# Causal masking of the transposed attention scores moved from TensorE to a bitwise keep on GpSimd, with the GpSimd tail work interleaved into the step order

A Trainium2 kernel in raw Bass, reviewed for correctness before it was run.

## The reference

~~~python
import numpy as np
import jax
import jax.numpy as jnp
def _softmax(x, axis=-1):
    return jax.nn.softmax(x, axis=axis)
def _gelu(x):
    return jax.nn.gelu(x, approximate=True)
def _silu(x):
    return jax.nn.silu(x)
def _sigmoid(x):
    return jax.nn.sigmoid(x)
def _layernorm(x, axis=-1, eps=1e-05):
    m = jnp.mean(x, axis=axis, keepdims=True)
    v = jnp.var(x, axis=axis, keepdims=True)
    return (x - m) / jnp.sqrt(v + eps)
def _scatter_add(tgt, idx, src, axis=0):
    return tgt.at[idx].add(src)
def _segment_sum(src, seg, n):
    return jax.ops.segment_sum(src, seg, n)
kernel_name = 'mk_macaron_d2_jaxref_r4_fb6e44'
def setup_inputs(seed: int=0):
    np.random.seed(seed)
    _w = jnp.asarray
    def _L0_attn_setup():
        import jax, jax.numpy as jnp
        import numpy as np
        N_HEAD = 16
        L_PARAM = 2
        def _build_sets(T, Lp):
            sets = []
            L = 2 ** Lp
            while L <= T:
                for i in range(T // L):
                    sets.append((i * L, (i + 1) * L - 1))
                L *= 2
            return np.asarray(sets, dtype=np.int32)
        def _get_slice(x_cum, l_idx, r_idx):
            r = x_cum[:, :, r_idx, :]
            l = x_cum[:, :, l_idx - 1, :] * (l_idx >= 1)[None, None, :, None]
            return r - l
        key = jax.random.key(seed)
        k1, k2, k3 = jax.random.split(key, 3)
        B, T, C = (2, 512, 256)
        x = jax.random.normal(k1, (B, T, C), dtype=jnp.float32)
        W_attn = jax.random.normal(k2, (3 * C, C), dtype=jnp.float32) * 0.02
        W_proj = jax.random.normal(k3, (C, C), dtype=jnp.float32) * 0.02
        return {'x': x, 'W_attn': W_attn, 'W_proj': W_proj}
    _L0_attn_in = _L0_attn_setup()
    def _L0_ffn_setup():
        import jax, jax.numpy as jnp
        import numpy as np
        INT4_QMAX = 7.0
        def simulate_quantize_int4(w):
            scale = jnp.max(jnp.abs(w)) / INT4_QMAX
            q = jnp.clip(jnp.round(w / scale), -8.0, 7.0)
            return q * scale
        key = jax.random.key(seed)
        k_x, k_w, k_bias, k_a, k_b = jax.random.split(key, 5)
        d_in, features, rank = (256, 256, 16)
        x = jax.random.normal(k_x, (4, 2048, d_in), dtype=jnp.float32)
        kernel = jax.random.normal(k_w, (d_in, features), dtype=jnp.float32)
        bias = jax.random.normal(k_bias, (features,), dtype=jnp.float32)
        a = jax.random.normal(k_a, (d_in, rank), dtype=jnp.float32) * (1.0 / np.sqrt(d_in))
        b = jax.random.normal(k_b, (rank, features), dtype=jnp.float32) * 0.01
        return {'x': x, 'kernel': kernel, 'bias': bias, 'a': a, 'b': b}
    _L0_ffn_in = _L0_ffn_setup()
    def _L1_attn_setup():
        import jax, jax.numpy as jnp
        import numpy as np
        DIM = 256
        B, N = (8, 1024)
        EPS = 1e-06
        key = jax.random.key(seed)
        k1, k2, k3, k4 = jax.random.split(key, 4)
        x = jax.random.normal(k1, (B, N, DIM), dtype=jnp.float32)
        s = 1.0 / np.sqrt(DIM)
        W_qkv = jax.random.uniform(k2, (3 * DIM, DIM), jnp.float32, -s, s)
        W_out = jax.random.uniform(k3, (DIM, DIM), jnp.float32, -s, s)
        b_out = jax.random.uniform(k4, (DIM,), jnp.float32, -s, s)
        return {'x': x, 'W_qkv': W_qkv, 'W_out': W_out, 'b_out': b_out}
    _L1_attn_in = _L1_attn_setup()
    def _L1_ffn_setup():
        import jax, jax.numpy as jnp
        import numpy as np
        E, G, TOPK = (32, 16, 2)
        HID, INTER, A_INTER = (256, 512, 128)
        CAP_FACTOR = 1.25
        SCALE = 0.05
        def _stats(x):
            mean = x.mean(-1, keepdims=True)
            std = jnp.std(x, axis=-1, keepdims=True, ddof=1)
            mn = x.min(-1, keepdims=True)
            mx = x.max(-1, keepdims=True)
            l2 = jnp.linalg.norm(x, axis=-1, keepdims=True)
            sp = (jnp.abs(x) < 1e-06).astype(x.dtype).mean(-1, keepdims=True)
            return jnp.concatenate([mean, std, mn, mx, l2, sp], -1)
        key = jax.random.key(seed)
        ks = jax.random.split(key, 8)
        B, N = (4, 256)
        s = lambda k, shape, sc: jax.random.normal(k, shape, jnp.float32) * sc
        return {'x': jax.random.normal(ks[0], (B, N, HID), jnp.float32), 'r1_w': s(ks[1], (HID // 2, HID + 6), 0.02), 'r1_b': jnp.zeros((HID // 2,), jnp.float32), 'r2_w': s(ks[2], (E, HID // 2), 0.02), 'w_up': s(ks[3], (E, 2 * INTER, HID), 0.02), 'w_down': s(ks[4], (E, HID, INTER), 0.02), 'a_up': s(ks[5], (G, 2 * A_INTER, HID), 0.02), 'a_down': s(ks[6], (G, HID, A_INTER), 0.02)}
    _L1_ffn_in = _L1_ffn_setup()
    _d = {'L0_attn_x': _L0_attn_in['x'], 'L0_attn_W_attn': _L0_attn_in['W_attn'], 'L0_attn_W_proj': _L0_attn_in['W_proj'], 'L0_ffn_kernel': _L0_ffn_in['kernel'], 'L0_ffn_bias': _L0_ffn_in['bias'], 'L0_ffn_a': _L0_ffn_in['a'], 'L0_ffn_b': _L0_ffn_in['b'], 'L1_attn_W_qkv': _L1_attn_in['W_qkv'], 'L1_attn_W_out': _L1_attn_in['W_out'], 'L1_attn_b_out': _L1_attn_in['b_out'], 'L1_ffn_r1_w': _L1_ffn_in['r1_w'], 'L1_ffn_r1_b': _L1_ffn_in['r1_b'], 'L1_ffn_r2_w': _L1_ffn_in['r2_w'], 'L1_ffn_w_up': _L1_ffn_in['w_up'], 'L1_ffn_w_down': _L1_ffn_in['w_down'], 'L1_ffn_a_up': _L1_ffn_in['a_up'], 'L1_ffn_a_down': _L1_ffn_in['a_down']}
    _x0 = _d['L0_attn_x']
    _d['L0_attn_x'] = jax.random.normal(jax.random.fold_in(jax.random.key(seed), 1), (4, 1024, 256), dtype=_x0.dtype)
    del _x0
    return _d
def reference(L0_attn_x, L0_attn_W_attn, L0_attn_W_proj, L0_ffn_kernel, L0_ffn_bias, L0_ffn_a, L0_ffn_b, L1_attn_W_qkv, L1_attn_W_out, L1_attn_b_out, L1_ffn_r1_w, L1_ffn_r1_b, L1_ffn_r2_w, L1_ffn_w_up, L1_ffn_w_down, L1_ffn_a_up, L1_ffn_a_down):
    def _L0_attn_ref(x, W_attn, W_proj):
        import jax, jax.numpy as jnp
        import numpy as np
        N_HEAD = 16
        L_PARAM = 2
        def _build_sets(T, Lp):
            sets = []
            L = 2 ** Lp
            while L <= T:
                for i in range(T // L):
                    sets.append((i * L, (i + 1) * L - 1))
                L *= 2
            return np.asarray(sets, dtype=np.int32)
        def _get_slice(x_cum, l_idx, r_idx):
            r = x_cum[:, :, r_idx, :]
            l = x_cum[:, :, l_idx - 1, :] * (l_idx >= 1)[None, None, :, None]
            return r - l
        B, T, C = x.shape
        nh, hs = (N_HEAD, C // N_HEAD)
        scale = 1.0 / np.sqrt(hs).astype(np.float32)
        qkv = x @ W_attn.T
        q, k, v = jnp.split(qkv, 3, axis=2)
        q = q.reshape(B, T, nh, hs).transpose(0, 2, 1, 3)
        k = k.reshape(B, T, nh, hs).transpose(0, 2, 1, 3)
        v = v.reshape(B, T, nh, hs).transpose(0, 2, 1, 3)
        k_cum = jnp.cumsum(k, axis=2)
        v_cum = jnp.cumsum(v, axis=2)
        sets = _build_sets(T, L_PARAM)
        l_idx = jnp.asarray(sets[:, 0])
        r_idx = jnp.asarray(sets[:, 1])
        K = _get_slice(k_cum, l_idx, r_idx)
        V = _get_slice(v_cum, l_idx, r_idx)
        t = jnp.arange(T)
        mask = t[:, None] >= r_idx[None, :]
        att_logits = jnp.einsum('bhtd,bhsd->bhts', q, K) * scale
        att_logits = jnp.where(mask[None, None], att_logits, -jnp.inf)
        Lmin = 2 ** L_PARAM
        tail_len = t % Lmin + 1
        l_tail = t - tail_len + 1
        K_tail = _get_slice(k_cum, l_tail, t)
        V_tail = _get_slice(v_cum, l_tail, t)
        att_tail = jnp.sum(q * K_tail, axis=-1) * scale
        logits = jnp.concatenate([att_logits, att_tail[..., None]], axis=-1)
        att = jax.nn.softmax(logits, axis=-1)
        out = jnp.einsum('bhts,bhsd->bhtd', att[..., :-1], V) + att[..., -1:] * V_tail
        out = out.transpose(0, 2, 1, 3).reshape(B, T, C)
        return out @ W_proj.T
    def _L0_ffn_ref(x, kernel, bias, a, b):
        import jax, jax.numpy as jnp
        import numpy as np
        INT4_QMAX = 7.0
        def simulate_quantize_int4(w):
            scale = jnp.max(jnp.abs(w)) / INT4_QMAX
            q = jnp.clip(jnp.round(w / scale), -8.0, 7.0)
            return q * scale
        w = simulate_quantize_int4(kernel)
        y = jnp.einsum('bsd,df->bsf', x, w) + bias
        lora = jnp.einsum('bsr,rf->bsf', jnp.einsum('bsd,dr->bsr', x, a), b)
        return y + lora
    def _L1_attn_ref(x, W_qkv, W_out, b_out):
        import jax, jax.numpy as jnp
        import numpy as np
        DIM = 256
        B, N = (8, 1024)
        EPS = 1e-06
        qkv = jnp.einsum('bnd,ed->bne', x, W_qkv)
        q, k, v = jnp.split(qkv, 3, axis=-1)
        q = jax.nn.relu(q) + EPS
        k = jax.nn.relu(k) + EPS
        kv = jnp.einsum('bnd,bne->bde', k, v)
        z = 1.0 / (jnp.einsum('bnd,bd->bn', q, k.sum(axis=1)) + EPS)
        attn = jnp.einsum('bnd,bde,bn->bne', q, kv, z)
        return jnp.einsum('bne,fe->bnf', attn, W_out) + b_out
    def _L1_ffn_ref(x, r1_w, r1_b, r2_w, w_up, w_down, a_up, a_down):
        import jax, jax.numpy as jnp
        import numpy as np
        E, G, TOPK = (32, 16, 2)
        HID, INTER, A_INTER = (256, 512, 128)
        CAP_FACTOR = 1.25
        SCALE = 0.05
        def _stats(x):
            mean = x.mean(-1, keepdims=True)
            std = jnp.std(x, axis=-1, keepdims=True, ddof=1)
            mn = x.min(-1, keepdims=True)
            mx = x.max(-1, keepdims=True)
            l2 = jnp.linalg.norm(x, axis=-1, keepdims=True)
            sp = (jnp.abs(x) < 1e-06).astype(x.dtype).mean(-1, keepdims=True)
            return jnp.concatenate([mean, std, mn, mx, l2, sp], -1)
        B, N, C = x.shape
        xf = x.reshape(-1, C)
        T = xf.shape[0]
        cap = int(CAP_FACTOR * T / E)
        ri = jnp.concatenate([xf, _stats(xf)], -1)
        h = jax.nn.gelu(ri @ r1_w.T + r1_b, approximate=False)
        probs = jax.nn.softmax(h @ r2_w.T, -1)
        topp, topi = jax.lax.top_k(probs, TOPK)
        wnorm = topp / topp.sum(-1, keepdims=True)
        eids = jnp.arange(E)
        hit = topi[..., None] == eids
        routed = hit.any(1)
        Wc = jnp.where(hit, wnorm[..., None], 0.0).sum(1)
        score = jnp.where(routed, probs, -jnp.inf)
        idx = jnp.argsort(-score, axis=0)[:cap].T
        valid = jnp.take_along_axis(routed.T, idx, 1)
        w = jnp.take_along_axis(Wc.T, idx, 1) * valid
        xe = xf[idx]
        up = jnp.einsum('eci,eji->ecj', xe, w_up)
        gate, upv = jnp.split(up, 2, axis=-1)
        hact = jax.nn.silu(gate) * upv
        ye = jnp.einsum('ecj,eoj->eco', hact, w_down)
        out = jnp.zeros((T, C), xf.dtype).at[idx.reshape(-1)].add((w[..., None] * ye).reshape(-1, C))
        Wmask = jnp.zeros((T, E), xf.dtype).at[idx, eids[:, None]].add(w)
        gw = SCALE * Wmask.reshape(T, G, E // G).sum(-1)
        aup = jnp.einsum('tc,gjc->tgj', xf, a_up)
        ag, av = jnp.split(aup, 2, axis=-1)
        ah = jax.nn.silu(ag) * av
        ay = jnp.einsum('tgj,goj->tgo', ah, a_down)
        out = out + jnp.einsum('tg,tgo->to', gw, ay)
        return out.reshape(B, N, C)
    x = L0_attn_x
    x = x + 0.5 * _L0_ffn_ref(_layernorm(x, axis=-1), L0_ffn_kernel, L0_ffn_bias, L0_ffn_a, L0_ffn_b)
    x = x + _L0_attn_ref(_layernorm(x, axis=-1), L0_attn_W_attn, L0_attn_W_proj)
    x = x + 0.5 * _L0_ffn_ref(_layernorm(x, axis=-1), L0_ffn_kernel, L0_ffn_bias, L0_ffn_a, L0_ffn_b)
    x = x + 0.5 * _L1_ffn_ref(_layernorm(x, axis=-1), L1_ffn_r1_w, L1_ffn_r1_b, L1_ffn_r2_w, L1_ffn_w_up, L1_ffn_w_down, L1_ffn_a_up, L1_ffn_a_down)
    x = x + _L1_attn_ref(_layernorm(x, axis=-1), L1_attn_W_qkv, L1_attn_W_out, L1_attn_b_out)
    x = x + 0.5 * _L1_ffn_ref(_layernorm(x, axis=-1), L1_ffn_r1_w, L1_ffn_r1_b, L1_ffn_r2_w, L1_ffn_w_up, L1_ffn_w_down, L1_ffn_a_up, L1_ffn_a_down)
    return x
_drawn_inputs = setup_inputs
def setup_inputs(seed=0):
    import zlib
    import numpy as np
    out = dict(_drawn_inputs(seed))
    spreads = {'L1_ffn_r1_b': (0.0, 0.8)}
    factors = {'L0_ffn_a': 8.0,
     'L0_ffn_b': 8.0,
     'L1_attn_W_qkv': 8.0,
     'L1_attn_W_out': 8.0,
     'L1_attn_b_out': 8.0,
     'L1_ffn_r1_w': 8.0,
     'L1_ffn_r2_w': 8.0,
     'L1_ffn_w_up': 8.0,
     'L1_ffn_w_down': 8.0,
     'L1_ffn_a_up': 8.0,
     'L1_ffn_a_down': 8.0}
    for name, (base, spread) in spreads.items():
        noise = np.random.default_rng([zlib.crc32(name.encode()), seed]).standard_normal(out[name].shape)
        drawn = base * np.exp(spread * noise) if base else spread * noise
        out[name] = jnp.asarray(drawn.astype(out[name].dtype))
    for name, factor in factors.items():
        out[name] = (out[name] * factor).astype(out[name].dtype)
    return out
~~~

## The kernel before

This version passed the check below.

Parts that the change does not touch are left out, as marked.

~~~python
import itertools
from contextlib import ExitStack
import concourse.bass as bass
from concourse import mybir
ALU = mybir.AluOpType
ACT = mybir.ActivationFunctionType
F32 = mybir.dt.float32
BF16 = mybir.dt.bfloat16
I32 = mybir.dt.int32
AX_X = mybir.AxisListType.X
RMAX = bass.bass_isa.ReduceOp.max
P = 128
BATCH, SEQ, C = 4, 1024, 256
TOKENS = BATCH * SEQ
TILES = TOKENS // P
CC = C // P
GT = 4
GROUP = GT * P
GROUPS = TILES // GT
LN_EPS = 1e-5
class Shared:
    pass
class Stage:
    def __init__(self, nc, name):
        self.nc, self.name, self.ctx, self.sems = nc, name, ExitStack(), []
    def sb(self, name, shape, dt=F32):
        return self.ctx.enter_context(self.nc.sbuf_tensor(f"{self.name}_{name}", shape, dt))
    def sem(self, name):
        self.sems.append(self.nc.alloc_semaphore(name=f"{self.name}_{name}"))
# ... lines 30 to 47 left out
def setup(nc, s, w_dram, b_dram, a_dram, lora_b_dram, x_dram):
    st = Stage(nc, "setup")
    sb, sem = st.sb, st.sem
    RANK = a_dram.shape[0]
# ... lines 52 to 65 left out
    with nc.Block(no_gpsimd_drain=True) as block:
        @block.sync
        def _(sp):
            sp.dma_start(w[:], w_dram.rearrange("(k p) f -> p k f", p=P)).then_inc(w_in, 16)
            sp.dma_start(aT[:], a_dram).then_inc(lora_in, 16)
            sp.dma_start(lb[:], lora_b_dram).then_inc(lora_in, 16)
            sp.dma_start(bias_raw[:], b_dram.rearrange("(o c) -> o c", o=1).broadcast_to([P, C])).then_inc(lora_in, 16)
            for g in range(GROUPS):
                sp.dma_start(s.x[:, GT * g:GT * g + GT, :], x_view[g]).then_inc(x_in[g], 16)
# ... lines 75 to 91 left out
        def _(v):
# ... lines 93 to 96 left out
            v.wait_ge(ident_made, 1)
            nc.vector.tensor_copy(s.identb[:], s.ident[:]).then_inc(ident_bf, 1)
            for g in range(GROUPS):
                v.wait_ge(x_in[g], 16)
# ... lines 101 to 144 left out
def ffn(nc, s, name):
# ... lines 146 to 151 left out
    TURNS = GROUPS // 2
    with nc.Block(no_gpsimd_drain=True) as block:
        @block.gpsimd
        def _(pool):
            pool.wait_ge(var_made, 1)
            rstd_of(nc, s).then_inc(rstd_made, 1)
            with pool.Fori(0, TURNS) as i:
                for b in range(2):
                    pool.wait_ge(normed, 2 * i + b + 1)
                    xg = s.x[:, bass.ds((2 * i + b) * GT, GT), :]
                    nc.gpsimd.tensor_tensor(xg, xg, s.ffn_bias[:].rearrange("p (o c) -> p o c", o=1)
                                            .broadcast_to([P, GT, C]), ALU.add).then_inc(biased, 1)
        @block.vector
        def _(v):
# ... lines 166 to 188 left out
        def _(pe):
            def turn(g, b, first=False):
                pe.wait_ge(normed, g + 1)
                if not first:
                    pe.wait_ge(copied, g - 1)
                transpose_group(nc, s, 2 * b, xn[:, b]).then_inc(turned, 1)
            def multiply(g, b, first=False):
                pe.wait_ge(copied, g + 1)
                if not first:
# ... lines 198 to 217 left out
        def _(act):
            def copy(g, b, first=False):
                act.wait_ge(turned, g + 1)
                if not first:
# ... lines 222 to 229 left out
def alloc_shared(nc, s):
    s.x = nc.alloc_sbuf_tensor("x_res", [P, TILES, C], F32)
    s.stats = nc.alloc_sbuf_tensor("x_stats", [P, TILES, 6], F32)
    s.mean = nc.alloc_sbuf_tensor("mean", [P, TILES], F32)
    s.vtmp = nc.alloc_sbuf_tensor("var_tmp", [P, TILES], F32)
    s.veps = nc.alloc_sbuf_tensor("var_eps", [P, TILES], F32)
    s.rstd = nc.alloc_sbuf_tensor("rstd", [P, TILES], F32)
    s.mhalf = nc.alloc_sbuf_tensor("minus_half", [P, TILES], F32)
    s.ident = nc.alloc_sbuf_tensor("ident", [P, P], F32)
    s.identb = nc.alloc_sbuf_tensor("ident_bf16", [P, P], BF16)
    s.ffn_w = nc.alloc_sbuf_tensor("ffn_w", [P, CC, C], F32)
    s.ffn_bias = nc.alloc_sbuf_tensor("ffn_bias", [P, C], F32)
    s.ps = nc.alloc_psum_tensor("psum", [P, 8, 512], F32)
HEADS, HD = 16, 16
QUAD = 4
QUADS = HEADS // QUAD
BT = SEQ // P
BG = SEQ // GROUP
SETS = SEQ // 2
SC = SETS // P
MASKED = -1e30
NPART = 3
Q_PARTS = (0, 0, 1, 0, 2, 1)
K_PARTS = (0, 1, 0, 2, 0, 1)
MROW = len(Q_PARTS) * HD
# ... lines 255 to 273 left out
def attention(nc, s, wqkv_dram, wproj_dram, router_drams):
# ... lines 275 to 284 left out
    o.q_parts = nc.dram_tensor("q_parts", (BATCH, NPART, C, SEQ), BF16, kind="Internal").ap()
    o.k_parts = nc.dram_tensor("k_parts", (BATCH, NPART, C, SETS), BF16, kind="Internal").ap()
    o.v_tails = nc.dram_tensor("v_tails", (BATCH, P, BT, C), F32, kind="Internal").ap()
# ... lines 288 to 294 left out
def load_quad(sp, o, n, k_hat, q_hat, landed):
    b, q = n // QUADS, n % QUADS
    rows = slice(q * QUAD * HD, (q + 1) * QUAD * HD)
    for i, part in enumerate(K_PARTS):
        sp.dma_start(k_hat[i * HD:(i + 1) * HD], o.k_parts[b, part, rows].rearrange("(h d) t -> d h t", d=HD)).then_inc(landed, 16)
    for i, part in enumerate(Q_PARTS):
        sp.dma_start(q_hat[i * HD:(i + 1) * HD], o.q_parts[b, part, rows].rearrange("(h d) t -> d h t", d=HD)).then_inc(landed, 16)
def attention_front(nc, s, o, wqkv_dram):
    st = Stage(nc, "attnf")
# ... lines 304 to 354 left out
    with nc.Block(no_gpsimd_drain=True) as block:
        @block.sync
        def _(sp):
            banks.start(sp)
            sp.dma_start(w[:], wqkv_dram.rearrange("(k p) f -> p k f", p=P)).then_inc(w_in, 16)
            for b in range(BATCH):
# ... lines 361 to 369 left out
                for k in range(BT // 2):
                    sp.wait_ge(taken[u_vt[b, k].bank], u_vt[b, k].after(0))
                sp.dma_start(o.v_tails[b], v_tail[:]).then_inc(vt_out, 16)
                for n in range(NPART):
                    sp.wait_ge(k_split, NPART * b + n + 1)
# ... lines 375 to 381 left out
        def _(pool):
# ... lines 383 to 412 left out
            for b in range(BATCH):
                for j in range(SC):
                    ones = nc.gpsimd.tensor_copy(values_of(o, b, j)[:, :, HD:HD + 1],
                                                 row_keep[:, j % 2:j % 2 + 1].rearrange("p (o n) -> p o n", o=1)
                                                 .broadcast_to([P, HEADS, 1]))
            ones.then_inc(const_made, 1)
            pool.wait_ge(const_made, 1)
# ... lines 420 to 434 left out
        def _(v):
# ... lines 436 to 494 left out
            v.wait_ge(mask_turned, 1)
            nc.vector.tensor_copy(o.mask_st[:], s.ps[:, 7, 0:2 * P]).then_inc(mask_taken, 1)
            for b in range(BATCH):
                z = b % 2
# ... lines 499 to 506 left out
                nc.vector.tensor_copy(o.tail_l[:, b].rearrange("p t h -> p (t h)"),
                                      s.ps[:, u.bank, 0:BT * HEADS]).then_inc(taken[u.bank], 1)
        @block.tensor
        def _(pe):
# ... lines 511 to 526 left out
            def batch(b):
# ... lines 528 to 558 left out
                for k in range(BT):
                    for f in range(CC):
                        at = k * HEADS + f * (HEADS // CC)
                        ins = nc.tensor.matmul(s.ps[:, u.bank, at:at + HEADS // CC], prod[:, f, k * P:(k + 1) * P],
                                               head_sum[:], start=True, stop=True)
                ins.then_inc(full[u.bank], 1)
# ... lines 565 to 575 left out
        def _(act):
# ... lines 577 to 592 left out
            for b in range(BATCH):
# ... lines 594 to 599 left out
                for g in range(BG):
                    for f in range(CC):
                        u = u_q[b, g, f]
                        evac(u, qT[:, z, f, g * GROUP:(g + 1) * GROUP], s.ps[:, u.bank, :], HD ** -0.5)
                if b + 1 < BATCH:
                    turned(b + 1)
                if b >= 1:
                    act.wait_ge(vt_out, 16 * b)
                for k in range(BT // 2):
                    u = u_vt[b, k]
                    evac(u, v_tail[:, 2 * k:2 * k + 2, :].rearrange("p k c -> p (k c)"), s.ps[:, u.bank, :])
                if b >= 1:
                    act.wait_ge(k_split, NPART * b)
                for f in range(CC):
                    evac(u_k[b, f], kT[:, f, :], s.ps[:, u_k[b, f].bank, :])
                for j in range(SC):
                    u = u_v[b, j]
                    evac(u, values_of(o, b, j)[:, :, 0:HD], s.ps[:, u.bank, 0:C].rearrange("p (h d) -> p h d", d=HD),
                         row_keep[:, j % 2:j % 2 + 1])
    st.close()
def attention_main(nc, s, o, wproj_dram, router_drams):
    st = Stage(nc, "attnm")
    sb, sem = st.sb, st.sem
    RQ, NPROB = 5, 8
    NQ = BATCH * QUADS
    q_hat = [o.q_first] + [sb(f"q_hat{r}", [P, QUAD, SEQ], BF16) for r in range(1, RQ)]
    k_hat = [o.k_first] + [sb(f"k_hat{r}", [P, QUAD, SETS], BF16) for r in range(1, RQ)]
    v_tail = sb("v_tail", [P, 2, BT, C])
    top = sb("top", [P, 2, BT, HEADS])
    tail_p = sb("tail_p", [P, 2, BT, HEADS])
    m_res = sb("m_res", [P, BT, QUAD])
    m_part = sb("m_part", [P, 2, BT, NPART * QUAD], BF16)
    mT = sb("mT", [NPART * QUAD, 2, SEQ], BF16)
    prob = sb("prob", [P, NPROB, GROUP])
    oT = sb("oT", [P, 2, QUADS, SEQ])
    tail_v = sb("tail_v", [P, 2, C])
    on = sb("on", [P, 2, C])
    onT = sb("onT", [P, 2, CC, P])
    den = sb("den", [P, 2, HEADS])
    router = RouterSetup(st, s, router_drams)
    wp, wp_in = sb("wp", [P, CC, C]), sem("wp_in")
    A_TILES = [(0, 1), (2, 3), (4,), (5,), (6,), (7,)]
    B_BLOCKS = [(0, 0, 0), (0, 1, 256), (1, 0, 0), (1, 1, 0), (1, 2, 0), (1, 3, 256)]
    NI = QUAD * len(A_TILES)
    def backs():
        at = {}
        for b in range(BATCH - 1):
            first = NI * (QUADS * b + QUADS + 2) + 10
            for k in range(BT):
                at[first + 8 * k] = ("O1", b, k, None)
                at[first + 8 * k + 4] = ("O2", b, k, None)
                at[first + 8 * k + 6] = ("O3", b, k, None)
        return at
    def steps():
        at = backs()
        for i in range(NQ + 2):
            a = [("A", i, h, t) for h in range(QUAD) for t in range(len(A_TILES))] if i < NQ else []
            b = [("B", i - 2, h, t) for t in range(len(B_BLOCKS)) for h in range(QUAD)] if i >= 2 else []
            for n in range(NI):
                if n == 6 and 1 <= i <= NQ:
                    yield ("MT", i - 1, None, None)
                    if i % QUADS == 0:
                        yield ("TE", i // QUADS - 1, None, None)
                if n == 10 and 1 <= i <= NQ and i % QUADS == 0:
                    yield ("TW", i // QUADS - 1, None, None)
                if a:
                    yield a[n]
                if b:
                    yield b[n]
                if NI * i + n in at:
                    yield at[NI * i + n]
            if a:
                yield ("M", i, None, None)
    STEPS = list(steps())
    banks = Banks(st)
    full, taken = banks.full, banks.taken
    u_a, u_b, u_o, u_m, u_ot, u_ont, u_out, na, nb = {}, {}, {}, {}, {}, {}, {}, 0, 0
    for kind, q, h, t in STEPS:
        if kind == "A":
            u_a[q, h, t] = banks.use(na % (5 if q < 2 else 2))
            na += 1
        elif kind == "B":
            u_b[q, h, t] = banks.use(2 + nb % 3 if q < NQ - 2 else nb % 5)
            nb += 1
            if h == 0 and t in (0, 2):
                u_o[q, t // 2] = banks.use(5 + t // 2)
        elif kind == "MT":
            u_m[q] = banks.use(7)
        elif kind == "O1":
            u_ot[q, h] = banks.use(7)
        elif kind == "O2":
            u_ont[q, h] = banks.use(7)
        elif kind == "O3":
            u_out[q, h] = banks.use(7)
    LAST = BATCH - 1
    for k in range(BT):
        u_ot[LAST, k], u_ont[LAST, k], u_out[LAST, k] = banks.use(k % 2), banks.use(2 + k % 2), banks.use(4 + k % 2)
    BLOCKS = [(q, t) for kind, q, h, t in STEPS if kind == "B" and h == 0]
    B_ORDER = {(q, h, t): n for n, (q, h, t) in enumerate((q, h, t) for kind, q, h, t in STEPS if kind == "B")}
    dve, probs_used, m_split, tl_ready, tail_exp, weighted, tailv_made, on_made, ones_made = (
        sem(n) for n in ("dve", "probs_used", "m_split", "tl_ready", "tail_exp", "weighted", "tailv_made", "on_made", "ones_made"))
    hat_in = [sem(f"hat_in{r}") for r in range(RQ)]
    m_in = [sem(f"m_in{z}") for z in range(2)]
    vt_in = [sem(f"vt_in{z}") for z in range(2)]
    HAT = 16 * (len(K_PARTS) + len(Q_PARTS))
    with nc.Block(no_gpsimd_drain=True) as block:
        @block.sync
        def _(sp):
            banks.start(sp)
            def load(n):
                r = n % RQ
                if n >= RQ:
                    for h in range(QUAD):
                        u = u_b[n - RQ, h, len(B_BLOCKS) - 1]
                        sp.wait_ge(taken[u.bank], u.after(0))
                load_quad(sp, o, n, k_hat[r], q_hat[r], hat_in[r])
            def maxima(n):
                sp.wait_ge(taken[7], u_m[n].after(0))
                for part in range(NPART):
                    sp.dma_start(q_hat[n % RQ][MROW + part:MROW + part + 1], mT[part * QUAD:(part + 1) * QUAD, n % 2, :]).then_inc(m_in[n % 2], 16)
            def tails(b):
                if b >= 2:
                    sp.wait_ge(tailv_made, BT * (b - 1))
                sp.dma_start(v_tail[:, b % 2], o.v_tails[b]).then_inc(vt_in[b % 2], 16)
            for n in range(1, RQ - 1):
                load(n)
            sp.dma_start(wp[:], wproj_dram.rearrange("(k p) f -> p k f", p=P)).then_inc(wp_in, 16)
            router.load(sp)
            for i in range(1, NQ + 1):
                maxima(i - 1)
                if i % QUADS == 2:
                    tails(i // QUADS)
                if i + RQ - 2 < NQ:
                    load(i + RQ - 2)
        @block.gpsimd
        def _(pool):
            for k in k_hat:
                ins = nc.gpsimd.memset(k[MROW:MROW + NPART].rearrange("p h t -> p (h t)"), 1.0)
            ins.then_inc(ones_made, 1)
            pool.wait_ge(ones_made, 1)
            router.constants(nc, pool)
            for b in range(BATCH):
                for k in range(BT):
                    if k == 0:
                        pool.wait_ge(weighted, b + 1)
                        pool.wait_ge(vt_in[b % 2], 16 * (b // 2 + 1))
                    if BT * b + k >= 2:
                        pool.wait_ge(on_made, BT * b + k - 1)
                    nc.gpsimd.tensor_tensor(tail_v[:, k % 2].rearrange("p (h d) -> p h d", d=HD),
                                            v_tail[:, b % 2, k].rearrange("p (h d) -> p h d", d=HD),
                                            tail_p[:, b % 2, k, :].rearrange("p (h o) -> p h o", o=1).broadcast_to([P, HEADS, HD]),
                                            ALU.mult).then_inc(tailv_made, 1)
        @block.vector
        def _(v):
            chain = Chain(v, dve)
            def highest(n, h, t):
                u, tiles = u_a[n, h, t], A_TILES[t]
                width = (tiles[0] // 2 + 1) * P
                v.wait_ge(full[u.bank], u.after(0))
                hh = n % QUADS * QUAD + h
                nc.vector.tensor_reduce(top[:, n // QUADS % 2, tiles[0]:tiles[-1] + 1, hh:hh + 1],
                                        s.ps[:, u.bank, 0:len(tiles) * width].rearrange("p (t n) -> p t n", n=width),
                                        AX_X, ALU.max).then_inc(taken[u.bank], 1)
            def maxima(n):
                b, q, z = n // QUADS, n % QUADS, n // QUADS % 2
                for t in range(-5, 0):
                    u = u_a[n, QUAD - 1, len(A_TILES) + t]
                    v.wait_ge(taken[u.bank], u.after(0))
                heads = slice(q * QUAD, (q + 1) * QUAD)
                mp = m_part[:, n % 2].rearrange("p t (n h) -> p t n h", n=NPART)
                chain.link(nc.vector.tensor_tensor(top[:, z, :, heads], top[:, z, :, heads], o.tail_l[:, b, :, heads], ALU.max))
                if n >= 2:
                    v.wait_ge(full[7], u_m[n - 2].after(0))
                chain.link(nc.vector.tensor_scalar(mp[:, :, 0], top[:, z, :, heads], -1.0, None, ALU.mult))
                chain.link(nc.vector.scalar_tensor_tensor(out=m_res[:], in0=top[:, z, :, heads], scalar=-1.0,
                                                          in1=mp[:, :, 0], op0=ALU.mult, op1=ALU.subtract))
                chain.link(nc.vector.tensor_copy(mp[:, :, 1], m_res[:]))
                nc.vector.tensor_tensor(mp[:, :, 2], m_res[:], mp[:, :, 1], ALU.subtract).then_inc(m_split, 1)
                if q == QUADS - 1:
                    if b >= 2:
                        v.wait_ge(tailv_made, BT * (b - 1))
                    nc.vector.tensor_tensor(tail_p[:, z], o.tail_l[:, b], top[:, z], ALU.subtract).then_inc(tl_ready, 1)
                v.wait_ge(m_split, n + 1)
            def weigh(b):
                z = b % 2
                v.wait_ge(tail_exp, b + 1)
                nc.vector.tensor_tensor(tail_p[:, z], tail_p[:, z], o.tail_count[:].rearrange("p (t o) -> p t o", o=1)
                                        .broadcast_to([P, BT, HEADS]), ALU.mult).then_inc(weighted, 1)
                v.wait_ge(weighted, b + 1)
            def normal(b, k):
                u = u_ot[b, k]
                by_head = s.ps[:, u.bank, :].rearrange("p (h d) -> p h d", d=32)
                v.wait_ge(full[u.bank], u.after(0))
                chain.link(nc.vector.tensor_tensor(den[:, k % 2], by_head[:, :, HD], tail_p[:, b % 2, k, :], ALU.add))
                v.wait_ge(tailv_made, BT * b + k + 1)
                n = BT * b + k
                if n >= 2:
                    before = u_ont[(n - 2) // BT, (n - 2) % BT]
                    v.wait_ge(full[before.bank], before.after(0))
                nc.vector.tensor_tensor(on[:, k % 2].rearrange("p (h d) -> p h d", d=HD), by_head[:, :, 0:HD],
                                        tail_v[:, k % 2].rearrange("p (h d) -> p h d", d=HD),
                                        ALU.add).then_inc(taken[u.bank], 1)
                chain.link(nc.vector.reciprocal(den[:, k % 2], den[:, k % 2]))
                v.wait_ge(taken[u.bank], u.after(0))
                nc.vector.tensor_tensor(on[:, k % 2].rearrange("p (h d) -> p h d", d=HD),
                                        on[:, k % 2].rearrange("p (h d) -> p h d", d=HD),
                                        den[:, k % 2].rearrange("p (h o) -> p h o", o=1).broadcast_to([P, HEADS, HD]),
                                        ALU.mult).then_inc(on_made, 1)
            def update(b, k):
                u = u_out[b, k]
# ... lines 810 to 813 left out
                nc.vector.bn_stats(s.stats[:, BT * b + k, :], xk)
            for kind, n, h, t in STEPS:
                if kind == "A":
                    highest(n, h, t)
                elif kind == "M":
                    maxima(n)
                elif kind == "TW":
                    weigh(n)
                elif kind == "O1":
                    normal(n, h)
                elif kind == "O3":
                    update(n, h)
                    if (n, h) == (0, BT - 1):
                        router.fold_mean(nc, v)
            for k in range(BT):
                normal(LAST, k)
                if k >= 1:
                    update(LAST, k - 1)
            update(LAST, BT - 1)
        @block.tensor
        def _(pe):
            def scores_a(n, h, t):
                u, r = u_a[n, h, t], n % RQ
                pe.wait_ge(taken[u.bank], u.before(0))
                for i, tile in enumerate(A_TILES[t]):
                    width = (tile // 2 + 1) * P
                    out = s.ps[:, u.bank, i * width:(i + 1) * width]
                    nc.tensor.matmul(out[:, width - P:width], s.identb[:], o.mask_ts[:, tile % 2, :], start=(i == 0), stop=False,
                                     skip_group_check=True)
                    ins = nc.tensor.matmul(out, q_hat[r][0:MROW, h, tile * P:(tile + 1) * P], k_hat[r][0:MROW, h, 0:width],
                                           start=False, stop=True, skip_group_check=True)
                ins.then_inc(full[u.bank], 1)
            def scores_b(n, h, t):
                u, r, (g, j, at) = u_b[n, h, t], n % RQ, B_BLOCKS[t]
                pe.wait_ge(taken[u.bank], u.before(0))
                if j >= 2 * g:
                    nc.tensor.matmul(s.ps[:, u.bank, at:at + 2 * P], s.identb[:], o.mask_st[:], start=True, stop=False,
                                     skip_group_check=True)
                nc.tensor.matmul(s.ps[:, u.bank, at:GROUP], k_hat[r][0:MROW + NPART, h, j * P:(j + 1) * P],
                                 q_hat[r][0:MROW + NPART, h, g * GROUP + at:(g + 1) * GROUP],
                                 start=(j < 2 * g), stop=True, skip_group_check=True).then_inc(full[u.bank], 1)
            def values(n, t):
                g, j, at = B_BLOCKS[t]
                u = u_o[n, g]
                if j == 0:
                    pe.wait_ge(taken[u.bank], u.before(0))
                for h in range(QUAD):
                    i = B_ORDER[n, h, t]
                    pe.wait_ge(taken[u_b[n, h, t].bank], u_b[n, h, t].after(0))
                    first = ((n // QUADS * SC + j) * HEADS + n % QUADS * QUAD + h) * (HD + 1)
                    ins = nc.tensor.matmul(s.ps[32 * h:32 * h + 32, u.bank, at:GROUP], o.v_aug[:, first:first + 32],
                                           prob[:, i % NPROB, at:GROUP], start=(j == 0), stop=(t in (1, 5)),
                                           skip_group_check=True)
                ins.then_inc(full[u.bank] if t in (1, 5) else probs_used, 1)
            def turn_m(n):
                pe.wait_ge(m_split, n + 1)
                pe.wait_ge(taken[7], u_m[n].before(0))
                dst = s.ps[0:NPART * QUAD, 7, :].bitcast(BF16)
                for k in range(BT):
                    ins = nc.tensor.transpose(dst[:, k * P:(k + 1) * P], m_part[:, n % 2, k, :], s.identb[:])
                ins.then_inc(full[7], 1)
            def out_turn(b, k):
                u = u_ot[b, k]
                if k == 0:
                    for g in range(BG):
                        made = u_o[QUADS * b + QUADS - 1, g]
                        pe.wait_ge(taken[made.bank], made.after(0))
                pe.wait_ge(taken[u.bank], u.before(0))
                for q in range(QUADS):
                    ins = nc.tensor.transpose(s.ps[:, u.bank, q * P:(q + 1) * P], oT[:, b % 2, q, k * P:(k + 1) * P], s.ident[:])
                ins.then_inc(full[u.bank], 1)
            def on_turn(b, k):
                u = u_ont[b, k]
                pe.wait_ge(on_made, BT * b + k + 1)
                pe.wait_ge(taken[u.bank], u.before(0))
                for c in range(CC):
                    ins = nc.tensor.transpose(s.ps[:, u.bank, c * P:(c + 1) * P], on[:, k % 2, c * P:(c + 1) * P], s.ident[:])
                ins.then_inc(full[u.bank], 1)
            def project(b, k):
# ... lines 893 to 900 left out
            pending = None
            for kind, n, h, t in STEPS:
                if kind == "A":
                    if h == 0 and t == 0 and n > 0:
                        pe.wait_ge(hat_in[n % RQ], HAT * (n // RQ + (n % RQ > 0)))
                    scores_a(n, h, t)
                elif kind == "B":
                    if h == 0 and t == 0:
                        pe.wait_ge(m_in[n % 2], 16 * NPART * (n // 2 + 1))
                        if n == 0:
# ... lines 911 to 920 left out
                elif kind == "O2":
                    on_turn(n, h)
                elif kind == "O3":
                    project(n, h)
            values(*pending)
            out_turn(LAST, 0)
            for k in range(BT):
                if k + 1 < BT:
                    out_turn(LAST, k + 1)
                on_turn(LAST, k)
                project(LAST, k)
        @block.scalar
        def _(act):
# ... lines 934 to 936 left out
            def take_o(n, t):
                if t in (1, 5):
                    g = t // 4
                    b, q = n // QUADS, n % QUADS
                    if b >= 2 and q == 0:
                        for k in range(BT):
                            read = u_ot[b - 2, k]
# ... lines 944 to 952 left out
            blocks = used = 0
            for kind, n, h, t in STEPS:
                if kind == "B":
                    if h == 0 and blocks >= 2:
                        n2, t2 = BLOCKS[blocks - 2]
                        if t2 in (1, 5):
                            u = u_o[n2, t2 // 4]
                            act.wait_ge(full[u.bank], u.after(0))
                        else:
                            used += 1
                            act.wait_ge(probs_used, used)
                    u, i, at = u_b[n, h, t], B_ORDER[n, h, t], B_BLOCKS[t][2]
                    act.wait_ge(full[u.bank], u.after(0))
                    nc.scalar.activation(prob[:, i % NPROB, at:GROUP], s.ps[:, u.bank, at:GROUP],
                                         ACT.Exp).then_inc(taken[u.bank], 1)
                    if h == QUAD - 1:
# ... lines 969 to 975 left out
                elif kind == "TE":
                    act.wait_ge(tl_ready, n + 1)
                    nc.scalar.activation(tail_p[:, n % 2], tail_p[:, n % 2], ACT.Exp).then_inc(tail_exp, 1)
                elif kind == "O2":
                    turned(n, h)
            take_o(*BLOCKS[-1])
            for k in range(BT):
                turned(LAST, k)
    st.close()
EXPERTS, INTER, GROUPS_A, A_INTER = 32, 512, 16, 128
CAP = int(1.25 * TOKENS / EXPERTS)
SLOTS = EXPERTS * CAP
SCALE_A = 0.05
HIDDEN = C // 2
STATS = 5
PAIRS = (INTER + A_INTER) // P
EQ = 4
ST_TILES = EQ * CAP // P
SLOT_TILES = SLOTS // P
ROW = C + 16
SPARE = ST_TILES * P
QUADS_E = EXPERTS // EQ
VALUES = 2
HALF = EXPERTS // 2
PARTS = P // HALF
PT = TILES // PARTS
COLS = PT * P
HIGH = [4 ** k for k in range(6, -1, -1)]
LOW = [4 ** k for k in range(7, -1, -1)]
ROUNDS = len(HIGH) + len(LOW)
TWO = [(0, 1), (2, 3), (4,)]
class RouterSetup:
    def __init__(self, st, s, drams):
        self.s, self.drams = s, drams
        self.loaded, self.pool_chain = st.sem("loaded"), st.sem("router_chain")
        self.mean_w = st.sb("mean_w", [P, HIDDEN])
        self.ints = st.sb("ints", [P, EXPERTS + CAP + 2 * TILES + 1 + ST_TILES], I32)
        self.mine = st.sb("mine", [P, P], F32)
    def load(self, sp):
# ... lines 1015 to 1017 left out
        sp.dma_start(s.r1s[:], r1s_dram).then_inc(loaded, 16)
        sp.dma_start(mean_w[:], mean_dram.rearrange("(o h) -> o h", o=1).broadcast_to([P, HIDDEN])).then_inc(loaded, 16)
        sp.dma_start(s.r1b[:], r1b_dram.rearrange("(h o) -> h o", o=1)).then_inc(loaded, 16)
        sp.dma_start(s.r2[:], r2_dram).then_inc(loaded, 16)
    def constants(self, nc, pool):
# ... lines 1023 to 1036 left out
        chain.link(nc.gpsimd.tensor_copy(s.same_e[:].rearrange("p (j e) -> p j e", e=HALF), self.mine[:, 0:HALF].rearrange(
            "p (o e) -> p o e", o=1).broadcast_to([P, PARTS, HALF])))
        chain.link(nc.gpsimd.tensor_copy(s.fold[:], s.ident[:, 0:VALUES * HALF]))
        for j in range(1, P // (VALUES * HALF)):
# ... lines 1041 to 1061 left out
def alloc_moe(nc, s):
# ... lines 1063 to 1081 left out
    s.xn_rows = nc.dram_tensor("xn_rows", (TOKENS, ROW), F32, kind="Internal").ap()
    s.x_sum = nc.dram_tensor("x_sum", (TOKENS + SPARE, C), F32, kind="Internal").ap()
# ... lines 1084 to 1126 left out
class Choice:
# ... lines 1128 to 1159 left out
    def bind(self, v):
        self.chain = Chain(v, self.dve)
    def scores(self, v, key, prob):
        for g in range(PT):
            tiles = slice(g, TILES, PT)
            self.nc.vector.scalar_tensor_tensor(
                out=self.above[:, g * P:(g + 1) * P].rearrange("p (j e) -> p j e", e=HALF), in0=self.of_half(key)[:, tiles],
                scalar=-1.0, in1=self.of_half(prob)[:, tiles], op0=ALU.add, op1=ALU.add).then_inc(self.scored, 1)
    def halves(self, v):
        nc = self.nc
        v.wait_ge(self.score_copied, 1)
        bits = self.score[:].bitcast(I32)
        nc.vector.memset(self.one[:], 1.0)
        nc.vector.tensor_scalar(self.n_above[:].bitcast(I32), bits, 16, None, ALU.arith_shift_right).then_inc(self.halved, 1)
        nc.vector.tensor_scalar(self.n_equal[:].bitcast(I32), bits, 0xFFFF, None, ALU.bitwise_and).then_inc(self.halved, 1)
        nc.vector.tensor_scalar(self.tries[:], self.s.tries_no[:], float(HIGH[0]), None, ALU.mult).then_inc(self.tried, 1)
    def lows_in(self, v):
# ... lines 1177 to 1281 left out
    def lows(self, pool):
        pool.wait_ge(self.halved, 2)
        self.nc.gpsimd.tensor_scalar(self.equal[:], self.n_equal[:].bitcast(I32), 0.5, None, ALU.add).then_inc(self.low_made, 1)
    def values(self, pool):
        nc, s, m = self.nc, self.s, self.m
# ... lines 1287 to 1295 left out
    def highs(self, act):
        act.wait_ge(self.halved, 2)
        self.nc.scalar.activation(self.score[:], self.n_above[:].bitcast(I32), ACT.Copy, bias=0.5).then_inc(self.high_made, 1)
    def signs(self, act, k, split):
        act.wait_ge(self.tried, self.turn_of(k))
# ... lines 1301 to 1316 left out
    def total(self, pe, k, split):
# ... lines 1318 to 1325 left out
        nc.tensor.matmul(totals, s.same_e[:], self.under[:], start=not split, stop=True,
                         skip_group_check=True).then_inc(self.totaled, 1)
    def offsets(self, pe):
        nc, s = self.nc, self.s
# ... lines 1330 to 1354 left out
class RouterFront:
    RING = 3
# ... lines 1357 to 1488 left out
    def hidden(self, pe, g):
# ... lines 1490 to 1493 left out
        for c in range(CC):
            self.nc.tensor.matmul(s.ps[:, u.bank, :], s.r1[:, c, :], self.xnT[:, g % 2, c, :], start=(c == 0), stop=False)
        self.nc.tensor.matmul(s.ps[:, u.bank, :], s.r1s[:], self.statT[:, g % 2], start=False, stop=True).then_inc(self.full[u.bank], 1)
    def logits(self, pe, g):
        u, s = self.u_l[g], self.s
# ... lines 1499 to 1510 left out
def ffn_router(nc, s, name, m):
# ... lines 1512 to 1521 left out
    ORDER = []
# ... lines 1523 to 1534 left out
    with nc.Block(no_gpsimd_drain=True) as block:
# ... lines 1536 to 1542 left out
        def _(pool):
            def bias(g):
                pool.wait_ge(normed, g + 1)
                xg = s.x[:, GT * g:GT * g + GT, :]
                nc.gpsimd.tensor_tensor(xg, xg, s.ffn_bias[:].rearrange("p (o c) -> p o c", o=1)
                                        .broadcast_to([P, GT, C]), ALU.add).then_inc(biased, 1)
            pool.wait_ge(all_var, 1)
            rstd_of(nc, s).then_inc(all_rstd, 1)
# ... lines 1551 to 1651 left out
def route(nc, s, name, m):
# ... lines 1653 to 1661 left out
    with nc.Block(no_gpsimd_drain=True) as block:
# ... lines 1663 to 1682 left out
        def _(act):
            act.wait_ge(shifted, 1)
            nc.scalar.activation(prob[:], prob[:], ACT.Exp).then_inc(exped, 1)
            first.copy_scores(act)
            first.highs(act)
# ... lines 1688 to 1703 left out
        def _(v):
# ... lines 1705 to 1709 left out
            chain.link(nc.vector.tensor_reduce(top, prob[:], AX_X, ALU.max))
            nc.vector.tensor_tensor(prob[:], prob[:], per_expert(top), ALU.subtract).then_inc(shifted, 1)
            v.wait_ge(exped, 1)
            chain.link(nc.vector.tensor_reduce(total, prob[:], AX_X, ALU.add))
# ... lines 1714 to 1754 left out
def experts(nc, s, name, m):
# ... lines 1756 to 1759 left out
    QE = EQ * CAP
    TURNS = EXPERTS // (2 * EQ)
# ... lines 1762 to 1773 left out
    ORDER = []
# ... lines 1775 to 1797 left out
    HOTS = 8
    STEPS = [("halves", None), ("counts", 0)]
# ... lines 1800 to 1817 left out
    FIRST = with_steps()
# ... lines 1819 to 2060 left out
ATTN_EPS = 1e-6
def linear_router(nc, s, name, m, wqkv_dram, wout_dram, bout_dram):
    st = Stage(nc, name)
    sb, sem = st.sb, st.sem
    RING = 4
# ... lines 2066 to 2085 left out
    ORDER = []
# ... lines 2087 to 2135 left out
    with nc.Block(no_gpsimd_drain=True) as block:
        @block.sync
        def _(sp):
            banks.start(sp)
            for g in range(GROUPS):
                sp.dma_start(s.x[:, GT * g:GT * g + GT, :], x_view[g]).then_inc(x_in[g], 16)
                if g == 1:
                    sp.dma_start(w[:, :, 0:3 * C], wqkv_dram.rearrange("(k p) f -> p k f", p=P)).then_inc(w_in, 16)
                    sp.dma_start(wo, wout_dram.rearrange("(k p) f -> p k f", p=P)).then_inc(w_in, 16)
                    sp.dma_start(bias[:], bout_dram.rearrange("(o c) -> o c", o=1).broadcast_to([P, C])).then_inc(w_in, 16)
            for g in range(GROUPS):
                r.store(sp, g)
            r.stored(sp)
        @block.gpsimd
        def _(pool):
# ... lines 2151 to 2154 left out
            def add_bias(b):
                pool.wait_ge(normed, BG * b + BG)
                xb = s.x[:, b * BT:(b + 1) * BT, :]
                nc.gpsimd.tensor_tensor(xb, xb, bias[:].rearrange("p (o c) -> p o c", o=1)
                                        .broadcast_to([P, BT, C]), ALU.add).then_inc(biased, 1)
            nc.gpsimd.memset(v_row[:, :, C:C + 1], 1.0).then_inc(ones_made, 1)
            rstd(0)
# ... lines 2162 to 2438 left out
def kernel(L0_attn_x, L0_attn_W_attn, L0_attn_W_proj, L0_ffn_kernel, L0_ffn_bias, L0_ffn_a, L0_ffn_b, L1_attn_W_qkv,
# ... lines 2440 to 2463 left out
    for name, a in laid_out.items():
        arrays[f"in_{name}"] = np.ascontiguousarray(a)
        tensors[name] = nc.dram_tensor(f"in_{name}", a.shape, F32, kind="ExternalInput").ap()
    out = nc.dram_tensor("out", (TOKENS + SPARE, C), F32, kind="ExternalOutput").ap()
# ... lines 2468 to 2471 left out
~~~

## The change

In `attention_main` the second score pass added the causal mask with an extra identity matmul in every block on the diagonal. This version drops that matmul, takes the exponential of the unmasked scores, and lets GpSimd zero the forbidden entries by multiplying the bits of `prob`, read as int32, with a 0/1 table `keeps` derived once from `o.mask_st`. The integer view means that a forbidden entry becomes an exact zero. GpSimd now walks `STEPS` like the other engines, doing `keep` and the tail products in turn, and the value matmuls of diagonal blocks wait on `kept`.

~~~diff
--- before.py
+++ after.py
@@ -637,10 +637,12 @@
     onT = sb("onT", [P, 2, CC, P])
     den = sb("den", [P, 2, HEADS])
     router = RouterSetup(st, s, router_drams)
     wp, wp_in = sb("wp", [P, CC, C]), sem("wp_in")
+    keeps, keeps_made = sb("keeps", [P, 2 * P], I32), sem("keeps_made")
     A_TILES = [(0, 1), (2, 3), (4,), (5,), (6,), (7,)]
     B_BLOCKS = [(0, 0, 0), (0, 1, 256), (1, 0, 0), (1, 1, 0), (1, 2, 0), (1, 3, 256)]
+    ON_EDGE = [t for t, (g, j, at) in enumerate(B_BLOCKS) if j >= 2 * g]
     NI = QUAD * len(A_TILES)
     def backs():
         at = {}
         for b in range(BATCH - 1):
@@ -695,8 +697,10 @@
     for k in range(BT):
         u_ot[LAST, k], u_ont[LAST, k], u_out[LAST, k] = banks.use(k % 2), banks.use(2 + k % 2), banks.use(4 + k % 2)
     BLOCKS = [(q, t) for kind, q, h, t in STEPS if kind == "B" and h == 0]
     B_ORDER = {(q, h, t): n for n, (q, h, t) in enumerate((q, h, t) for kind, q, h, t in STEPS if kind == "B")}
+    KEPT = {at: n + 1 for n, at in enumerate(at for at in B_ORDER if at[2] in ON_EDGE)}
+    kept = sem("kept")
     dve, probs_used, m_split, tl_ready, tail_exp, weighted, tailv_made, on_made, ones_made = (
         sem(n) for n in ("dve", "probs_used", "m_split", "tl_ready", "tail_exp", "weighted", "tailv_made", "on_made", "ones_made"))
     hat_in = [sem(f"hat_in{r}") for r in range(RQ)]
     m_in = [sem(f"m_in{z}") for z in range(2)]
@@ -735,21 +739,37 @@
         def _(pool):
             for k in k_hat:
                 ins = nc.gpsimd.memset(k[MROW:MROW + NPART].rearrange("p h t -> p (h t)"), 1.0)
             ins.then_inc(ones_made, 1)
+            nc.gpsimd.tensor_scalar(keeps[:], o.mask_st[:], 0.0, None, ALU.is_ge).then_inc(keeps_made, 1)
             pool.wait_ge(ones_made, 1)
             router.constants(nc, pool)
-            for b in range(BATCH):
-                for k in range(BT):
-                    if k == 0:
-                        pool.wait_ge(weighted, b + 1)
-                        pool.wait_ge(vt_in[b % 2], 16 * (b // 2 + 1))
-                    if BT * b + k >= 2:
-                        pool.wait_ge(on_made, BT * b + k - 1)
-                    nc.gpsimd.tensor_tensor(tail_v[:, k % 2].rearrange("p (h d) -> p h d", d=HD),
-                                            v_tail[:, b % 2, k].rearrange("p (h d) -> p h d", d=HD),
-                                            tail_p[:, b % 2, k, :].rearrange("p (h o) -> p h o", o=1).broadcast_to([P, HEADS, HD]),
-                                            ALU.mult).then_inc(tailv_made, 1)
+            pool.wait_ge(keeps_made, 1)
+            def keep(n, h, t):
+                u, i, at = u_b[n, h, t], B_ORDER[n, h, t], B_BLOCKS[t][2]
+                pool.wait_ge(taken[u.bank], u.after(0))
+                edge = prob[:, i % NPROB, at:at + 2 * P].bitcast(I32)
+                nc.gpsimd.tensor_tensor(edge, edge, keeps[:], ALU.mult).then_inc(kept, 1)
+            def weigh_tail(b, k):
+                if k == 0:
+                    pool.wait_ge(weighted, b + 1)
+                    pool.wait_ge(vt_in[b % 2], 16 * (b // 2 + 1))
+                if BT * b + k >= 2:
+                    pool.wait_ge(on_made, BT * b + k - 1)
+                nc.gpsimd.tensor_tensor(tail_v[:, k % 2].rearrange("p (h d) -> p h d", d=HD),
+                                        v_tail[:, b % 2, k].rearrange("p (h d) -> p h d", d=HD),
+                                        tail_p[:, b % 2, k, :].rearrange("p (h o) -> p h o", o=1).broadcast_to([P, HEADS, HD]),
+                                        ALU.mult).then_inc(tailv_made, 1)
+            for kind, n, h, t in STEPS:
+                if kind == "B" and t in ON_EDGE:
+                    keep(n, h, t)
+                elif kind == "TW":
+                    weigh_tail(n, 0)
+                    weigh_tail(n, 1)
+                elif kind == "O3" and h + 2 < BT:
+                    weigh_tail(n, h + 2)
+            for k in range(2, BT):
+                weigh_tail(LAST, k)
         @block.vector
         def _(v):
             chain = Chain(v, dve)
             def highest(n, h, t):
@@ -845,22 +865,22 @@
                 ins.then_inc(full[u.bank], 1)
             def scores_b(n, h, t):
                 u, r, (g, j, at) = u_b[n, h, t], n % RQ, B_BLOCKS[t]
                 pe.wait_ge(taken[u.bank], u.before(0))
-                if j >= 2 * g:
-                    nc.tensor.matmul(s.ps[:, u.bank, at:at + 2 * P], s.identb[:], o.mask_st[:], start=True, stop=False,
-                                     skip_group_check=True)
                 nc.tensor.matmul(s.ps[:, u.bank, at:GROUP], k_hat[r][0:MROW + NPART, h, j * P:(j + 1) * P],
                                  q_hat[r][0:MROW + NPART, h, g * GROUP + at:(g + 1) * GROUP],
-                                 start=(j < 2 * g), stop=True, skip_group_check=True).then_inc(full[u.bank], 1)
+                                 start=True, stop=True, skip_group_check=True).then_inc(full[u.bank], 1)
             def values(n, t):
                 g, j, at = B_BLOCKS[t]
                 u = u_o[n, g]
                 if j == 0:
                     pe.wait_ge(taken[u.bank], u.before(0))
                 for h in range(QUAD):
                     i = B_ORDER[n, h, t]
-                    pe.wait_ge(taken[u_b[n, h, t].bank], u_b[n, h, t].after(0))
+                    if t in ON_EDGE:
+                        pe.wait_ge(kept, KEPT[n, h, t])
+                    else:
+                        pe.wait_ge(taken[u_b[n, h, t].bank], u_b[n, h, t].after(0))
                     first = ((n // QUADS * SC + j) * HEADS + n % QUADS * QUAD + h) * (HD + 1)
                     ins = nc.tensor.matmul(s.ps[32 * h:32 * h + 32, u.bank, at:GROUP], o.v_aug[:, first:first + 32],
                                            prob[:, i % NPROB, at:GROUP], start=(j == 0), stop=(t in (1, 5)),
                                            skip_group_check=True)
~~~

## The check

The check is the build for the chip, then a run in the instruction-level simulator with its race detector on. The run must end, and the outputs must be finite and agree with the reference within bounds. The ways it can end:

A. it passes
B. a data race: two accesses to the same memory (SBUF, PSUM or DRAM) that nothing orders, a PSUM bank conflict among them
C. a semaphore race: a wait that different increments can meet, or an increment or clear that is not ordered with a wait and can change what the wait sees
D. deadlock or hang: instructions wait on each other for ever, whether the build finds the cycle, the simulator stops, or the run times out
E. NaN or inf turns up in an output or on the way
F. wrong values: finite, but they differ from the reference by more than the check allows
G. a read of memory that was never written or still holds another tile's data, or an access out of bounds
H. the build refuses the kernel: no space, an operand or instruction that the hardware rules do not allow, or a check of the builder such as low-precision accumulation
I. the chip stops the program with an error

## The review, before the run

**Deadlock on the GpSimd queue.** This place deserves the least trust. GpSimd is in order, and PE's `values` now waits for it on diagonal blocks. `ON_EDGE` is t = 0, 1, 4, 5.

- At `TW` of batch b+1, step (i = 4b+8, n = 10), `weigh_tail(b+1, 0)` and `weigh_tail(b+1, 1)` wait for `on_made` 8b+7 and 8b+8. These come from `normal(b, 6)` and `normal(b, 7)`.
- `backs()` puts their `O1` at (4b+8, 10) and (4b+8, 18), both after `TW`. GpSimd therefore stalls while the others advance to n = 18.
- They can advance. The keeps for t = 0 and 1 (n = 0..7) precede `TW`. Blocks t = 2 and 3 (n = 8..15) need none. Block t = 4 starts at n = 16, and its `values` cannot run before its last score at n = 19.
- ACT at n = 12 and n = 16 waits only for `values` of t = 1 and t = 2.
- `normal(b, 7)` needs `weigh_tail(b, 7)`, issued at `O3(b, 5)`, step (4b+8, 8), before `TW`.
- Other `O3` steps wait for `normal(b, h)`, six steps earlier, and feed `normal(b, h+2)`, ten steps later.
- `tails(b)` on SP and `maxima` on DVE wait for `tailv_made` of batch b-2, finished by (4b, 8), well before both.
- For the last batch, `TW` at i = 16 gives k = 0 and 1, and the closing loop gives 2..7 after the last keep. Each batch still makes eight products in the old order, so `tailv_made` keeps its meaning.

**Ordering on `prob`.**
- ACT writes and increments `taken[u.bank]`. GpSimd waits `u.after(0)`, the same wait PE used before. GpSimd rewrites in place and increments `kept`. PE waits `KEPT[n, h, t]`.
- PE also reads columns beyond the keep (256:512 when `at` is 0). Those are ordered through GpSimd's own wait on ACT.
- Reuse: eight slots are two blocks. ACT waits at `h == 0` for `values` of the block two back, which itself waited for `kept`. No write overlaps the GpSimd rewrite.

**Semaphore counts.** `KEPT` enumerates `B_ORDER` in `STEPS` order, the order GpSimd issues in. That gives 16 quads × 4 blocks × 4 heads = 256 increments from one engine, and the last wait is 256. Successive uses of one bank are serialised by PE's `u.before(0)`, so `taken` cannot reach a value early.

**PSUM.** With the mask matmul gone, the single score matmul has `start=True, stop=True` over `at:GROUP`. No bank holds another open group, and ACT reads only `at:GROUP`. GpSimd never touches PSUM.

**Layout.** The removed product with `s.identb` was `mask_st` itself at columns `at:at+2*P`. `edge` covers the same [128, 256], including `at` = 256 up to 512. Zeros, negative zero included, compare as `>= 0`; -1e30 does not. `keeps_made` is waited before first use, and `mask_st` was finished in the previous block.

**Numerics.**
- The Trainium skill's GPSIMD page promises exact 32-bit integer arithmetic for add, not for multiply. If the multiply goes through fp32, bits near 10^9 round by at most 32. That is about 4e-6 relative on a probability, which is harmless. A zero factor gives zero either way.
- Unmasked scores: k has standard deviation about 0.32, and the longest set sums 1024 tokens. With the bias drift, scores have a standard deviation near 7, so extremes are about 40. Exp stays far below overflow at 88.

**Space and legality.**
- `keeps` costs 1 KiB per partition. The tensors of this phase add up to roughly 198 KiB of about 208 KiB usable, before the unseen router tensors. Room is likely but not proven.
- GpSimd int32 multiply, with equal dtypes, and a compare writing int32 are plain elementwise forms. They are the other small build risk.

Chances: A 80%, B 3%, C 2%, D 4%, E 2%, F 3%, G 1%, H 5%, I 0%.
Forecast: A.

## The result

The version failed with a data race.

~~~text
RaceCondition: Serialization hazard (Pool instruction with Q7 core 0 writing SBUF partitions 96-111 then Pool instruction with Q7 core 6 writing SBUF partitions 96-111): the earlier instruction is Pool instruction #83 and engine Pool is only synchronized with Pool instructions through #78 when the current instruction issues; two Q7 cores both reading, or both writing, the same 16 SBUF partitions at the same time can corrupt data and hang the Pool engine (seen on trn2 hardware). Make the Pool engine wait for the earlier instruction's completion before it issues the current one.
Earlier instruction:
I-2244 :  PL Memset out=[dt.bfloat16@attnm_k_hat4_set+196608:[[2048, 3], [1, 2048]]] mode=Const constant=16256  update:S[attnm_ones_made]++1
Current instruction:
I-2245 :  PL TensorScalarPtr out=[dt.int32@attnm_keeps_set:[[256, 128], [1, 256]]] in=[dt.bfloat16@attn_mask_st_set:[[256, 128], [1, 256]], 0] op0=AluOpType.is_ge reverse0=False op1=AluOpType.bypass reverse1=False apply_transpose=False is_tensor_scalar_addr=False is_scalar_tensor_tensor=False is_tensor_tensor_scan=False negate_second_output=False  update:S[attnm_keeps_made]++1
~~~

## The repair

A later version passed the same check. Against the failing version:

~~~diff
--- before.py
+++ after.py
@@ -734,22 +734,22 @@
                 if i % QUADS == 2:
                     tails(i // QUADS)
                 if i + RQ - 2 < NQ:
                     load(i + RQ - 2)
         @block.gpsimd
         def _(pool):
             for k in k_hat:
                 ins = nc.gpsimd.memset(k[MROW:MROW + NPART].rearrange("p h t -> p (h t)"), 1.0)
             ins.then_inc(ones_made, 1)
+            pool.wait_ge(ones_made, 1)
             nc.gpsimd.tensor_scalar(keeps[:], o.mask_st[:], 0.0, None, ALU.is_ge).then_inc(keeps_made, 1)
-            pool.wait_ge(ones_made, 1)
+            pool.wait_ge(keeps_made, 1)
             router.constants(nc, pool)
-            pool.wait_ge(keeps_made, 1)
             def keep(n, h, t):
                 u, i, at = u_b[n, h, t], B_ORDER[n, h, t], B_BLOCKS[t][2]
                 pool.wait_ge(taken[u.bank], u.after(0))
                 edge = prob[:, i % NPROB, at:at + 2 * P].bitcast(I32)
                 nc.gpsimd.tensor_tensor(edge, edge, keeps[:], ALU.mult).then_inc(kept, 1)
             def weigh_tail(b, k):
                 if k == 0:
                     pool.wait_ge(weighted, b + 1)
                     pool.wait_ge(vt_in[b % 2], 16 * (b // 2 + 1))
~~~

## Why

**The lines.** The change puts one new GpSimd instruction between an increment and the wait that belongs to it:

`ins.then_inc(ones_made, 1)`
`nc.gpsimd.tensor_scalar(keeps[:], o.mask_st[:], 0.0, None, ALU.is_ge).then_inc(keeps_made, 1)`
`pool.wait_ge(ones_made, 1)`

In the version before, the wait on `ones_made` stood directly after the memsets. No later GpSimd instruction could issue until the last memset had finished. In the failing version the compare issues while that memset may still be running.

**The partitions.** `Q_PARTS` has six entries and `HD` is 16, so `MROW` is 96. `NPART` is 3, so each memset on `k[MROW:MROW + NPART]` writes partitions 96 to 98. The tool's operand agrees: `attnm_k_hat4_set+196608:[[2048, 3], [1, 2048]]` has offset 196608 = 96 × 2048 and three partitions.

The compare writes `keeps` over 128 partitions: `[[256, 128], [1, 256]]`. In an instruction of that extent, partitions 96 to 111 are the share of core 6, since 6 × 16 = 96. The tool assigns the memset to core 0, on those same 16 partitions. Two cores can therefore be writing one 16-partition group at once. The rule that picks core 0 for a short operand starting at 96 is not shown, only its outcome in the message.

**The message.** The earlier instruction is #83, the memset of the fifth `k_hat` tensor. Pool is synchronised only through #78 when the compare issues. Five tensors give five memsets, which fits #79 to #83. The five memsets write the same three partitions and drew no report among themselves.

The two instructions share no bytes: one writes `k_hat4`, the other `keeps`. The report is about two cores on the same partitions, not about a wrong value read from memory.

**The repair.** Moving `pool.wait_ge(ones_made, 1)` above the `tensor_scalar` removes the reported hazard. The compare now issues only after the last memset has completed. This is a real order between the two instructions, and it is what the message asks for, so it cures the fault instead of hiding it.

The second move brings `pool.wait_ge(keeps_made, 1)` to before `router.constants(nc, pool)`. It has no part in the reported pair. It restores what the earlier version had, that the router constants start with no GpSimd instruction outstanding. The constants are only partly visible, and no run tries the first move without the second, so whether the second is needed is not settled (not run). It still orders the compare before the first `keep`.

Nothing else differs. The `keep` function, the walk over `STEPS`, `KEPT`, the removed mask matmul and the integer multiply are all in the version that passed. They have nothing to do with this failure.

## On a chip

The tool says that two Q7 cores writing the same 16 partitions at once can corrupt data and hang the Pool engine, and that this was seen on trn2 hardware. The Trainium skill's page "GPSIMD Engine Reference" supports the mechanism, that consecutive Pool instructions do not hold one core back for another, but its measured case is a stale read, not two writers. No run of this kernel on a chip is shown, so how often it would suffer is not shown.

## The review in hindsight

The review gave B 3% and forecast a pass. The gap lies beside the Layout line, which is true as it stands: "`keeps_made` is waited before first use, and `mask_st` was finished in the previous block." It checked the new compare against its data, the input and the later reader, and did not ask which GpSimd instruction was still running when it issued.

The review also says "GpSimd is in order". That holds for issue from the queue, and it carried the deadlock analysis correctly. It does not mean that one instruction is finished on all eight cores before the next begins.

The diff showed the place. The compare sits between `ins.then_inc(ones_made, 1)` and `pool.wait_ge(ones_made, 1)`. The old wait made GpSimd wait for its own memset although the next lines were not shown to read it, a sign that the wait served the engine itself. `MROW` = 96 with `NPART` = 3 against a 128-partition output shows the two extents differ and overlap, though not which core serves the short one; that came from the message.

The deadlock trace and the concerns about space, legality and numerics led to the right answer on those points. The repaired version, which leaves all of that code alone, passed.

## What to carry to other kernels

When a change inserts a GpSimd instruction, find the last GpSimd instruction that the engine has waited for and list every one issued since, and every one that follows up to the next wait that covers the inserted instruction. Compare start partitions and partition counts as well as bytes: a short operand starting at partition 96 and a 128-partition operand can put two Q7 cores on the same 16 partitions even in unrelated tensors. A wait by GpSimd on its own semaphore may be the only thing that separates two such instructions, so nothing should slip between the increment and that wait unchecked.
